# A change to a kernel

A Trainium2 kernel in raw Bass. Each change is traced through the code before it is run; then its result is given, and at the end why.

## The inputs

From the reference program:

~~~python
kernel_name = 'mk_adj_preln_d1_adj_r2_2ffb13'
_drawn_inputs = setup_inputs
def setup_inputs(seed: int=0):
    np.random.seed(seed)
    _w = jnp.asarray
    def _rec_inputs():
        import jax
        import jax.numpy as jnp
        _gk = jax.random.key(seed)
        x = -0.0001538 + 1 * jax.random.normal(jax.random.fold_in(_gk, 1), (64, 128, 384), jnp.float32)
        _a = jax.random.bernoulli(jax.random.fold_in(_gk, 2), 0.125, (64, 128, 128))
        _af = _a.astype(jnp.float32)
        _af = _af * jax.random.uniform(jax.random.fold_in(_gk, 3), (64, 128, 128), jnp.float32, 0.05, 0.999992)
        adj = _af
        return (x, adj)
    x, adj = _rec_inputs()
    def _L0_gnn_setup():
        import jax, jax.numpy as jnp
        import numpy as np
        B, N, D, H = (8, 512, 384, 12)
        HD = D // H
        def _split_heads(x):
            b, n, _ = x.shape
            return x.reshape(b, n, H, HD).transpose(0, 2, 1, 3)
        key = jax.random.key(seed)
        ks = jax.random.split(key, 10)
        input_graph = jax.random.normal(ks[0], (B, N, D), dtype=jnp.float32)
        u = jax.random.uniform(ks[1], (B, N, N), dtype=jnp.float32)
        keep = jax.random.uniform(ks[2], (B, N, N)) < 0.15
        adj = jnp.where(keep, u, 0.0)
        s = 1.0 / np.sqrt(D)
        Wq = jax.random.normal(ks[3], (D, D), dtype=jnp.float32) * s
        bq = jnp.zeros((D,), dtype=jnp.float32)
        Wk = jax.random.normal(ks[4], (D, D), dtype=jnp.float32) * s
        bk = jnp.zeros((D,), dtype=jnp.float32)
        Wv = jax.random.normal(ks[5], (D, D), dtype=jnp.float32) * s
        bv = jnp.zeros((D,), dtype=jnp.float32)
        beta = jnp.asarray(0.1, dtype=jnp.float32)
        return {'input_graph': input_graph, 'adj': adj, 'Wq': Wq, 'bq': bq, 'Wk': Wk, 'bk': bk, 'Wv': Wv, 'bv': bv, 'beta': beta}
    _L0_gnn_all = _L0_gnn_setup()
    _L0_gnn_in = {k: v for k, v in _L0_gnn_all.items() if k in ('Wq', 'bq', 'Wk', 'bk', 'Wv', 'bv', 'beta')}
    del _L0_gnn_all
    return {'x': x, 'adj': adj, 'L0_gnn_Wq': _L0_gnn_in['Wq'], 'L0_gnn_bq': _L0_gnn_in['bq'], 'L0_gnn_Wk': _L0_gnn_in['Wk'], 'L0_gnn_bk': _L0_gnn_in['bk'], 'L0_gnn_Wv': _L0_gnn_in['Wv'], 'L0_gnn_bv': _L0_gnn_in['bv'], 'L0_gnn_beta': _L0_gnn_in['beta']}
def setup_inputs(seed=0):
    import zlib
    import numpy as np
    out = dict(_drawn_inputs(seed))
    spreads = {'L0_gnn_bq': (0.0, 0.8), 'L0_gnn_bk': (0.0, 0.8), 'L0_gnn_bv': (0.0, 0.1)}
    factors = {}
    for name, (base, spread) in spreads.items():
        noise = np.random.default_rng([zlib.crc32(name.encode()), seed]).standard_normal(out[name].shape)
        drawn = base * np.exp(spread * noise) if base else spread * noise
        out[name] = jnp.asarray(drawn.astype(out[name].dtype))
    for name, factor in factors.items():
        out[name] = (out[name] * factor).astype(out[name].dtype)
    return out
~~~

## The kernel

This version passes the check below. Parts that the changes do not touch are left out, as marked.

~~~python
from contextlib import ExitStack
import concourse.bass as bass
from concourse import mybir
F32 = mybir.dt.float32
F32R = mybir.dt.float32r
ALU = mybir.AluOpType
ACT = mybir.ActivationFunctionType
HEADS = 12
GROUP = 4
EPS = 1e-5
MASKED = -9.0e15
LARGEST = 3.4028234663852886e38
TURN = -1.0
MASK_ORDER = [1, 0, 2, 3]
RING = 8
QK_UNITS = 6
STRETCH_1 = [[(0, 0, 7)], [(1, 4, 9), (2, 0, 2)], [(3, 0, 7)], [(4, 5, 9), (5, 0, 3)]]
STRETCH_2 = [[(0, 7, 9), (1, 0, 4)], [(2, 2, 9)], [(3, 7, 9), (4, 0, 5)], [(5, 3, 9)]]
STORE_1 = [[], [1], [], [4]]
STORE_2 = [[0], [], [3], []]
STORE_V = [[], [2], [], [5]]
WARM = [8, 2, 2, 3, 7]
SPLIT_ORDER = [0, 1, 2, 3, 4, 6, 5, 7, 8]
def gnn_attention(nc, x, adj, wq, bq, wk, bk, wv, bv, beta, out):
    B, N, D = x.shape
    HD = D // HEADS
    P = 128
    KC = D // P
    HC = P // HD
    NG = B // GROUP
    SCALE = float(HD) ** -0.5
    assert N == P and D % P == 0 and P % HD == 0 and KC == 3 and HC == 4 and NG == 16
    FIRST_LOOP, LAST_LOOP = 2, NG - 5
    FIRST_F = B - GROUP - 2
    x_v = x.rearrange("(g s) t d -> t g s d", s=GROUP)
    adj_v = adj.rearrange("(g s) q k -> q g s k", s=GROUP)
    with ExitStack() as ctx:
        def sb(name, shape, dt=F32):
            return ctx.enter_context(nc.sbuf_tensor(name, shape, dt))
        def pb(name, shape):
            return ctx.enter_context(nc.psum_tensor(name, shape, F32))
        def sem(name):
            return ctx.enter_context(nc.semaphore(name))
# ... lines 44 to 55 left out
        x_ring = sb("x_ring", [P, RING * GROUP * D])
# ... lines 57 to 60 left out
        xhat = sb("xhat", [P, GROUP, D])
        RUN = 2 * KC * HD
        xhat_blocks = sb("xhat_blocks", [P, 2 * HC * RUN])
        xhat_rows = nc.dram_tensor("xhat_rows", [2, P, HC * RUN], F32, kind="Internal").ap()
# ... lines 65 to 69 left out
        adj_in = [sb(f"adj_in{i}", [P, GROUP, N]) for i in range(2)]
        mask_term = sb("mask_term", [P, N])
        bias = [sb(f"bias{i}", [P, GROUP, N]) for i in range(2)]
        probs = sb("probs", [P, 2, HC, KC, N])
        v = sb("v", [P, 2, D])
        negmax = sb("negmax", [P, 2, HEADS])
        rowsum = sb("rowsum", [P, 2, HEADS])
        rinv = sb("rinv", [P, 2, HEADS])
        probsT = sb("probsT", [P, KC, HC * N])
        outT = sb("outT", [P, D])
        THREE = KC * HD
        out_blocks = sb("out_blocks", [P, D])
        out_rows = nc.dram_tensor("out_rows", [2, P, D], F32, kind="Internal").ap()
# ... lines 83 to 85 left out
        PT_ps = pb("PT_ps", [P, 2, 512])
# ... lines 87 to 93 left out
        w_first = sem("w_first")
        w_hi_ready, w_lo_dve, w_lo_pool = sem("w_hi_ready"), sem("w_lo_dve"), sem("w_lo_pool")
        bq_ready, beta_ready = sem("bq_ready"), sem("beta_ready")
        x_first = [sem(f"x_first{i}") for i in range(GROUP)]
        x_loaded = [sem(f"x_loaded{i}") for i in range(2)]
        adj_loaded = [sem(f"adj_loaded{i}") for i in range(2)]
        bn6_ready, stats_ready, eps_added, rstd_ready = sem("bn6_ready"), sem("stats_ready"), sem("eps_added"), sem("rstd_ready")
        xhat_ready, hT_in_psum = sem("xhat_ready"), sem("hT_in_psum")
# ... lines 102 to 105 left out
        qk_stored_act, qk_stored_dve = sem("qk_stored_act"), sem("qk_stored_dve")
        mask_ready, bias_ready = sem("mask_ready"), sem("bias_ready")
        v_in_psum, v_stored = sem("v_in_psum"), sem("v_stored")
        scores_in_psum, mask_begun = sem("scores_in_psum"), sem("mask_begun")
        masked_one, masked_two, masked = sem("masked_one"), sem("masked_two"), sem("masked")
        probs_ready = [sem(f"probs_ready{m}") for m in range(KC)]
        pT_in_psum = [sem(f"pT_in_psum{m}") for m in range(KC)]
        pT_stored = [sem(f"pT_stored{m}") for m in range(KC)]
        pv_done, outT_stored, out_in_psum = sem("pv_done"), sem("outT_stored"), sem("out_in_psum")
        out_rows_written, out_blocks_moved = sem("out_rows_written"), [sem(f"out_blocks_moved{i}") for i in range(2)]
        rinv_ready, normalised, y_ready = sem("rinv_ready"), sem("normalised"), sem("y_ready")
# ... lines 117 to 119 left out
        class Slot:
            def __init__(self, i, off, s):
# ... lines 122 to 130 left out
                self.O = 0 <= 4 * (n - 1) + s - 2 < B
                self.F = self.static and n >= NG
                self.L = self.O and not self.E
                self.W = self.O and not self.F
                before = 0 <= 4 * (n - 1) + s - 3 < FIRST_F
                self.moved, self.turned = [1] * before, [0] * (self.F and self.O and not self.L)
                self.between = self.A or s == GROUP - 1
                self.par = off % 2
                self.t = self.count(1)
                self.a = self.count(-1)
                self.e = self.a - 1
# ... lines 142 to 145 left out
                if self.static:
# ... lines 147 to 152 left out
                    self.norms, self.stats = [q for q in self.norms if q < B], [q for q in self.stats if q < B]
            def count(self, d):
                return 8 * self.i + (4 * (self.off + d) + self.s)
            def groups(self, d):
                return 2 * self.i + (self.off + d)
            def pairs(self, d):
                return self.i + ((self.off + d) // 2 + 1)
            def units(self, u):
                return 12 * self.i + (QK_UNITS * self.off + u)
            def stored_act(self, u):
                return 8 * self.i + (4 * self.off + (u // 3) * 2 + min(u % 3, 1) + 1)
            def stored_dve(self, u):
                return 4 * self.i + (2 * self.off + (u + 1) // 3)
            def ring(self, d, s):
                half, low = (self.off + d) // 2, (self.off + d) % 2
                return ((self.i + half) % (RING // 2)) * (2 * GROUP * D) + (low * GROUP + s) * D
            def written(self, d):
                return 4 * self.i + (2 * (self.off - 1) + (self.s - 2 - d) // 2)
            def place(self, q):
                if self.static:
                    return q % (2 * GROUP), q % (RING * GROUP) * D
                if q is self.norms[0]:
                    return self.par * GROUP + self.s, self.ring(2, self.s)
                s = self.s + 1
                return (self.par * GROUP + s) % (2 * GROUP), self.ring(2, s) if s < GROUP else self.ring(3, 0)
        def order(q):
            if isinstance(q, int) and 2 <= q // GROUP <= 3:
                return 2 * GROUP + 2 * (q % GROUP) + q // GROUP - 2
            return q
        def outT_last(m):
            return S_ps[:, m, 0:N]
        def pT_bank(z, m):
            if z.F:
                return (PT_ps[:, 0, :], G_ps[:, 0, :], G_ps[:, 1, :])[m]
            return PT_ps[:, m % 2, :]
        def started(count):
            return not isinstance(count, int) or count > 0
        def blocks_of(tile, s):
            pair = tile[:, s // 2 * HC * RUN:(s // 2 + 1) * HC * RUN]
            return pair.rearrange("p (c s k e) -> p s c k e", c=HC, s=2, k=KC)[:, s % 2, :, :, :]
        def hT_bank(z):
            return S_ps[:, 0 if z.A else z.s, 0:D]
# ... lines 195 to 217 left out
        def _(sp):
            def load_first(q):
                sp.dma_start(x_ring[:, q * D:(q + 1) * D], x[q, :, :]).then_inc(x_first[q], 16)
            def load_weights(c, w, first, last, landed):
                sp.dma_start(w_raw[:, :, c * D + first:c * D + last], w.rearrange("(k p) n -> p k n", p=P)[:, :, first:last]).then_inc(landed, 16)
            for q in range(GROUP):
                load_first(q)
            load_weights(0, wq, 0, P, w_first)
            load_weights(0, wq, P, D, w_loaded[0])
            with nc.allow_non_contiguous_dma(reason="bias columns, once"):
                sp.dma_start(bq_raw[:, :], bq.rearrange("(m p) -> p m", p=P)).then_inc(const_loaded, 16)
                sp.dma_start(bk_col[:, :], bk.rearrange("(m p) -> p m", p=P)).then_inc(const_loaded, 16)
            sp.dma_start(bv_rows[:, :], bv.rearrange("(a n) -> a n", a=1).broadcast_to([P, D])).then_inc(const_loaded, 16)
            sp.dma_start(beta_col[:, :], beta.rearrange("(a n) -> a n", a=1).broadcast_to([P, 1])).then_inc(const_loaded, 16)
            sp.dma_start(x_ring[:, GROUP * D:2 * GROUP * D].rearrange("p (s d) -> p s d", s=GROUP), x_v[:, 1, :, :]).then_inc(x_loaded[1], 16)
            load_weights(1, wk, 0, D, w_loaded[1])
            load_weights(2, wv, 0, D, w_loaded[2])
            def write_rows(pair):
                sp.dma_start(xhat_rows[pair, :, :], xhat_blocks[:, pair * HC * RUN:(pair + 1) * HC * RUN]).then_inc(rows_written[pair], 16)
            def read_blocks(pair):
                at = pair * HC * RUN
                for c in range(HC):
                    came = xhat_rows[pair, :, c * RUN:(c + 1) * RUN].rearrange("(r p) n -> p r n", r=HC)
                    goes = xhat_moved[c * HD:(c + 1) * HD, at:at + HC * RUN].rearrange("p (r n) -> p r n", r=HC)
                    sp.dma_start(goes, came).then_inc(blocks_moved[pair], 16)
            def slot(z):
                if z.W:
                    sp.wait_ge(outT_stored, z.o + 1)
                    sp.dma_start(out_rows[z.s % 2, :, :], out_blocks[:, :]).then_inc(out_rows_written, 16)
                if z.T and z.s == 0:
                    if started(z.groups(0)):
                        sp.wait_ge(bias_ready, z.count(0))
                    sp.dma_start(adj_in[(z.par + 1) % 2][:, :, :],
                                 adj_v[:, bass.ds(z.groups(1), 1), :, :].rearrange("q g s k -> q (g s) k")).then_inc(adj_loaded[(z.par + 1) % 2], 16)
                if z.s == 1 and not (z.static and z.groups(3) >= NG):
                    sp.wait_ge(stats_ready, z.count(1))
                    sp.dma_start(x_ring[:, bass.ds(z.ring(3, 0), GROUP * D)].rearrange("p (s d) -> p s d", s=GROUP),
                                 x_v[:, bass.ds(z.groups(3), 1), :, :].rearrange("t g s d -> t (g s) d")).then_inc(x_loaded[(z.par + 1) % 2], 16)
                if not (z.static and not 1 <= z.groups(0) <= NG - 3):
                    if z.s % 2 == 1:
                        sp.wait_ge(xhat_ready, order(z.count(2)) + 1)
                        write_rows(z.s // 2)
                    if z.s == 2:
                        sp.wait_ge(rows_written[0], 16 * z.groups(0))
                        read_blocks(0)
                if z.M and z.s == 0:
                    sp.wait_ge(rows_written[1], 16 * z.groups(-1))
                    read_blocks(1)
                if z.W:
                    sp.wait_ge(out_rows_written, 16 * (z.o + 1))
                    for b in range(HC):
                        came = out_rows[z.s % 2, :, b * THREE:(b + 1) * THREE].rearrange("(j p) n -> p j n", j=HC)
                        goes = out_moved[b * HD:(b + 1) * HD, z.s % 2, :].rearrange("p (j n) -> p j n", j=HC)
                        sp.dma_start(goes, came).then_inc(out_blocks_moved[z.s % 2], 16)
                for d in z.moved + z.turned:
                    sp.wait_ge(y_ready, z.o + 1 - d)
                    sp.dma_start(out[bass.ds(z.o - d, 1), :, :].rearrange("b t d -> t (b d)"),
                                 y[:, (z.s - d) % 2, :]).then_inc(out_written[(z.s - d) % 2], 16)
# ... lines 276 to 300 left out
            def weights_low(part):
                pool.wait_ge(w_hi_ready, SPLIT_ORDER.index(part) + 1)
                ws = slice(part * P, (part + 1) * P)
                nc.gpsimd.tensor_tensor(w_lo[:, :, ws], w_raw[:, :, ws], w_hi[:, :, ws].bitcast(F32), ALU.subtract).then_inc(w_lo_pool, 1)
# ... lines 305 to 323 left out
        def _(act):
# ... lines 325 to 331 left out
            def exponentials(z, m):
                e = (z.s - 1) % 2
                if m == 0:
                    act.wait_ge(masked, z.e + 1)
                    if started(z.e - 1):
                        act.wait_ge(rinv_ready, z.e - 1)
                for j in range(HC):
                    p = probs[:, e, j, m, :]
                    last = nc.scalar.activation(p, p, ACT.Exp, bias=negmax[:, e, j * KC + m:j * KC + m + 1], scale=TURN,
                                                accum_out=rowsum[:, e, m * HC + j:m * HC + j + 1])
                last.then_inc(probs_ready[m], 1)
            def store_probsT(z, m):
                act.wait_ge(pT_in_psum[m], z.e + 1)
                if (m == 0 or z.F and not z.A) and started(z.e):
                    act.wait_ge(pv_done, z.e)
                nc.scalar.copy(probsT[:, m, :], pT_bank(z, m)).then_inc(pT_stored[m], 1)
            def store_qk(z, u):
                act.wait_ge(qk_in_psum, z.units(u + 1))
                if started(z.count(-1) - z.s):
                    act.wait_ge(scores_in_psum, z.count(-1) - z.s)
                stored = qk_stored_dve if u % KC == 2 else qk_stored_act
                if u < KC:
                    nc.scalar.activation(qk[z.par][:, u, :], G_ps[:, u % 2, :], ACT.Identity, bias=bq_scaled[:, u:u + 1],
                                         scale=TURN * SCALE).then_inc(stored, 1)
                else:
                    nc.scalar.activation(qk[z.par][:, u, :], G_ps[:, u % 2, :], ACT.Identity,
                                         bias=bk_col[:, u - KC:u - KC + 1]).then_inc(stored, 1)
            def high_part(z):
                if z.M:
                    act.wait_ge(hT_ready, z.t - 11)
                else:
                    act.wait_ge(hT_in_psum, z.t + 1)
                if z.A:
                    act.wait_ge(v_in_psum, z.a + 1)
                nc.scalar.activation(h_hi[(z.par + 1) % 2][:, :, z.s * N:(z.s + 1) * N],
                                     hT_of(z).rearrange("p (k t) -> p k t", k=KC), ACT.Relu).then_inc(h_hi_stored, 1)
            def slot(z):
                if z.L:
                    act.wait_ge(third_pv, KC)
                    nc.scalar.copy(outT[:, (KC - 1) * N:], outT_last(KC - 1)).then_inc(third_outT[KC - 1], 1)
                if z.T and not z.P:
                    high_part(z)
                if z.E:
                    exponentials(z, 0)
                    exponentials(z, 1)
                    if not (z.F and not z.A):
                        store_probsT(z, 0)
                    exponentials(z, 2)
                    if z.F and not z.A:
                        store_probsT(z, 2)
                if z.P:
                    for u in STORE_1[z.s]:
                        store_qk(z, u)
                if z.M:
                    high_part(z)
                if z.E and not z.F:
                    store_probsT(z, 1)
# ... lines 389 to 411 left out
        def _(dve):
            def weights_low(part):
                dve.wait_ge(w_hi_ready, SPLIT_ORDER.index(part) + 1)
                ws = slice(part * P, (part + 1) * P)
                nc.vector.tensor_tensor(w_lo[:, :, ws], w_raw[:, :, ws], w_hi[:, :, ws].bitcast(F32), ALU.subtract).then_inc(w_lo_dve, 1)
            def moments(q, at, s):
                nc.vector.bn_stats(bn6[:, s, :], x_ring[:, bass.ds(at, D)]).then_inc(bn6_ready, 1)
# ... lines 419 to 421 left out
            def normalise(z, q):
                s, at = z.place(q)
                dve.wait_ge(rstd_ready, order(q) + 1)
                if z.X and q >= GROUP:
                    dve.wait_ge(hT_in_psum, q - 3)
                if isinstance(q, int) and q < 3 * GROUP:
                    goes, came = xhat[:, s % GROUP, :], x_ring[:, bass.ds(at, D)]
                else:
                    goes, came = blocks_of(xhat_blocks, s % GROUP), x_ring[:, bass.ds(at, D)].rearrange("p (k c e) -> p c k e", k=KC, c=HC)
                nc.vector.tensor_scalar(goes, came, meanvar[:, s, 0:1],
                                        rstd[:, s:s + 1], ALU.subtract, ALU.mult).then_inc(xhat_ready, 1)
            def transpose_blocks(z):
                if z.s % 2 == 0:
                    dve.wait_ge(blocks_moved[z.s // 2], 16 * HC * z.groups(-1))
                nc.vector.transpose(hT[:, z.s % 2, :].rearrange("p (k r e) -> p r k e", k=KC, r=HC), blocks_of(xhat_moved, z.s)).then_inc(hT_ready, 1)
# ... lines 437 to 442 left out
            def mask_terms(z):
                if z.s == 0:
                    dve.wait_ge(adj_loaded[z.par], 16 * z.pairs(0))
                if started(z.count(0)):
                    dve.wait_ge(bias_ready, z.count(0))
                nc.vector.tensor_scalar(mask_term[:, :], adj_in[z.par][:, z.s, :], 0.0, TURN * MASKED, ALU.is_le, ALU.mult).then_inc(mask_ready, 1)
# ... lines 449 to 456 left out
            def store_qk(z, u):
                dve.wait_ge(qk_in_psum, z.units(u + 1))
                if started(z.count(-1) - z.s):
                    dve.wait_ge(scores_in_psum, z.count(-1) - z.s)
                if u < KC:
                    if z.static and z.groups(0) == 1:
                        dve.wait_ge(bq_ready, 1)
                    nc.vector.tensor_scalar(qk[z.par][:, u, :], G_ps[:, u % 2, :], TURN * SCALE, bq_scaled[:, u:u + 1],
                                            ALU.mult, ALU.add).then_inc(qk_stored_dve, 1)
                else:
                    nc.vector.tensor_scalar(qk[z.par][:, u, :], G_ps[:, u % 2, :], bk_col[:, u - KC:u - KC + 1], None,
                                            ALU.add).then_inc(qk_stored_dve, 1)
            def store_outT(z):
                dve.wait_ge(pv_done, z.o + 1)
                if z.W:
                    if started(z.o):
                        dve.wait_ge(out_rows_written, 16 * z.o)
                    nc.vector.transpose(out_blocks[:, :].rearrange("p (b m d) -> p m b d", b=HC, m=KC),
                                        outT_ps.rearrange("p (m b e) -> p m b e", m=KC, b=HC)).then_inc(outT_stored, 1)
                    return
                if z.o > FIRST_F:
                    dve.wait_ge(out_in_psum, z.o - FIRST_F)
                nc.vector.tensor_copy(outT[:, :], outT_ps).then_inc(outT_stored, 1)
            def reciprocals(z):
                dve.wait_ge(probs_ready[2], z.o + 1)
                if started(z.o - 1):
                    dve.wait_ge(normalised, z.o - 1)
                nc.vector.reciprocal(rinv[:, z.s % 2, :], rowsum[:, z.s % 2, :]).then_inc(rinv_ready, 1)
            def mask(z):
                a = z.s % 2
                dve.wait_ge(bias_ready, z.a + 1)
                if started(z.a - 1):
                    dve.wait_ge(pT_in_psum[2], z.a - 1)
                dve.wait_ge(scores_in_psum, z.a + 1).then_inc(mask_begun, 1)
                for j, signal in zip(MASK_ORDER, (masked_one, masked_two, None, masked)):
                    for m in range(KC):
                        last = nc.vector.tensor_tensor_reduce(probs[:, a, j, m, :], S_ps[:, j, m * N:(m + 1) * N], bias[(z.par + 1) % 2][:, z.s, :],
                                                              1.0, LARGEST, ALU.add, ALU.min, negmax[:, a, j * KC + m:j * KC + m + 1])
                    if signal is not None:
                        last.then_inc(signal, 1)
            def quotient(z, d):
                dve.wait_ge(rinv_ready, z.o + 1 - d)
                half = (z.s - d) % 2
                if d in z.moved:
                    dve.wait_ge(out_blocks_moved[half], 16 * HC * (z.written(d) + 1))
                    came = out_moved[:, half, :]
                else:
                    dve.wait_ge(out_in_psum, z.o - FIRST_F + 1)
                    came = out_ps
                if started(z.written(d)):
                    dve.wait_ge(out_written[half], 16 * z.written(d))
                nc.vector.tensor_tensor(y[:, half, :].rearrange("p (h d) -> p h d", d=HD), came.rearrange("p (h d) -> p h d", d=HD),
                                        rinv[:, half, :].unsqueeze(2).broadcast_to([P, HEADS, HD]), ALU.mult).then_inc(normalised, 1)
            def add_bv(z):
                dve.wait_ge(v_in_psum, z.a + 1)
                if started(z.a - 1):
                    dve.wait_ge(pv_done, z.a - 1)
                nc.vector.tensor_tensor(v[:, z.s % 2, :], v_ps, bv_rows[:, :], ALU.add).then_inc(v_stored, 1)
            def store_probsT(z, m):
                dve.wait_ge(pT_in_psum[m], z.e + 1)
                dve.wait_ge(pv_done, z.e)
                nc.vector.tensor_copy(probsT[:, m, :], pT_bank(z, m)).then_inc(pT_stored[m], 1)
            def last_output(z):
                reciprocals(z)
                dve.wait_ge(out_in_psum, z.o - FIRST_F)
                for m in range(KC - 1):
                    dve.wait_ge(third_pv, m + 1)
                    nc.vector.tensor_copy(outT[:, m * N:(m + 1) * N], outT_last(m)).then_inc(third_outT[m], 1)
                dve.wait_ge(out_written[z.s % 2], 16 * z.written(0))
                dve.wait_ge(rinv_ready, z.o + 1)
                x_last = x_ring[:, z.place(z.o)[1]:z.place(z.o)[1] + D]
                for m in range(KC):
# ... lines 529 to 534 left out
            def slot(z):
# ... lines 536 to 548 left out
                    return
                if z.F and z.A:
                    mask(z)
                if z.O:
                    store_outT(z)
                if z.M:
                    transpose_blocks(z)
                for q in z.norms[:1]:
                    normalise(z, q)
                if z.O:
                    reciprocals(z)
                if z.A and not z.F:
                    mask(z)
                for d in z.moved:
                    quotient(z, d)
                if z.A:
                    add_bv(z)
                if z.F and z.A:
                    quotient(z, 0)
                    store_probsT(z, 1)
                    store_probsT(z, 2)
# ... lines 570 to 577 left out
                    weights_low(2 * KC + z.s - 1)
                for n, q in enumerate(z.stats):
                    s, at = z.place(q)
                    if z.static and q % GROUP == 0:
                        g = q // GROUP
                        dve.wait_ge(x_loaded[g % 2], 16 * ((g + 1) // 2))
                    elif not z.static and s % GROUP == 0:
                        dve.wait_ge(x_loaded[(z.par + 1) % 2], 16 * (z.i + 2))
                    moments(q, at, s)
                    if n == 0 and z.P and not first:
                        mask_terms(z)
# ... lines 589 to 606 left out
        def _(pe):
# ... lines 608 to 611 left out
            def project(z, u, first, last):
                pairs = [t for k in range(KC) for t in terms(z.par, k, slice(u * P, (u + 1) * P), slice(0, GROUP * N))]
                if first == 0:
                    if u == 0:
                        pe.wait_ge(h_lo_stored, z.count(1) - z.s)
                    if z.static and z.units(u) == 0:
                        pe.wait_ge(w_lo_dve, 1)
                    elif z.static and z.groups(0) == 0:
                        pe.wait_ge(w_lo_pool, u)
                    if u % 3 == 1:
                        if started(z.stored_dve(u - 2)):
                            pe.wait_ge(qk_stored_dve, z.stored_dve(u - 2))
                    elif started(z.stored_act(u - 2)):
                        pe.wait_ge(qk_stored_act, z.stored_act(u - 2))
                for n in range(first, last):
                    mm = nc.tensor.matmul(G_ps[:, u % 2, :], pairs[n][0], pairs[n][1], start=(n == 0), stop=(n == len(pairs) - 1))
                if last == len(pairs):
                    mm.then_inc(qk_in_psum, 1)
            def scores(z):
                if started(z.a):
                    pe.wait_ge(masked, z.a)
                    pe.wait_ge(v_stored, z.a)
                pe.wait_ge(h_lo_stored, z.t)
                if z.s == 0:
                    pe.wait_ge(qk_stored_act, z.stored_act(-2))
                ts = slice(z.s * N, (z.s + 1) * N)
                qk_a = qk[(z.par + 1) % 2]
                for m in range(KC):
                    if z.s == 0 and m == KC - 1:
                        pe.wait_ge(qk_stored_dve, z.stored_dve(-1))
                    for j in range(HC):
                        rs = slice(j * HD, (j + 1) * HD)
                        last = nc.tensor.matmul(S_ps[:, j, m * N:(m + 1) * N], qk_a[rs, m, ts], qk_a[rs, KC + m, ts],
                                                start=True, stop=True, tile_position=(j * HD, 0))
                last.then_inc(scores_in_psum, 1)
            def probs_times_v(z):
                pe.wait_ge(v_stored, z.o + 1)
                if z.F:
                    pe.wait_ge(pT_stored[0], z.o + 1)
                    if z.o > FIRST_F:
                        pe.wait_ge(normalised, z.o)
                pe.wait_ge(pT_stored[2], z.o + 1)
                for m in range(KC):
                    for j in range(HC):
                        h = j * KC + m if z.W else m * HC + j
                        last = nc.tensor.matmul(outT_ps[j * HD:(j + 1) * HD, m * N:(m + 1) * N], v[:, z.s % 2, h * HD:(h + 1) * HD],
                                                probsT[:, h // HC, h % HC * N:(h % HC + 1) * N], start=True, stop=True, tile_position=(0, j * HD))
                last.then_inc(pv_done, 1)
            def transpose_probs(z, m):
                pe.wait_ge(probs_ready[m], z.e + 1)
                if z.F:
                    last_in_ring = z.e == B - GROUP - 1
                    pe.wait_ge(pT_stored[2 if last_in_ring and m == 0 else m], z.e)
                elif m == 0 and started(z.e):
                    pe.wait_ge(pT_stored[2], z.e)
                elif m == 1 and started(z.e):
                    pe.wait_ge(outT_stored, z.e)
                elif m == 2:
                    pe.wait_ge(pT_stored[0], z.e + 1)
                for j in range(HC):
                    last = nc.tensor.transpose(pT_bank(z, m)[:, j * N:(j + 1) * N], probs[:, (z.s - 1) % 2, j, m, :], ident[:, :])
                last.then_inc(pT_in_psum[m], 1)
            def transpose_out(z):
                pe.wait_ge(outT_stored, z.o + 1)
                for m in range(KC):
                    last = nc.tensor.transpose(out_ps[:, m * N:(m + 1) * N], outT[:, m * N:(m + 1) * N], ident[:, :])
                last.then_inc(out_in_psum, 1)
            def values(z):
                pe.wait_ge(masked_one, z.a + 1)
# ... lines 681 to 684 left out
                for n, (hh, ww) in enumerate(pairs):
                    last = nc.tensor.matmul(v_ps, hh, ww, start=(n == 0), stop=(n == len(pairs) - 1))
                last.then_inc(v_in_psum, 1)
            def transpose_xhat(z):
                pe.wait_ge(xhat_ready, z.t + 1)
                if z.A:
                    pe.wait_ge(masked_two, z.a + 1)
                elif started(z.t - 3):
                    pe.wait_ge(h_lo_stored, z.t - 3)
                for k in range(KC):
                    last = nc.tensor.transpose(hT_bank(z)[:, k * N:(k + 1) * N], xhat[:, z.s, k * P:(k + 1) * P], ident[:, :])
                last.then_inc(hT_in_psum, 1)
            def warm(count):
                for _ in range(count):
                    nc.tensor.matmul(G_ps[:, 1, 0:P], ident[:, :], ident[:, :], start=True, stop=True)
            def last_output(z):
                pe.wait_ge(v_stored, z.o + 1)
                pe.wait_ge(normalised, z.o)
                for m in range(KC):
                    pe.wait_ge(pT_stored[m], z.o + 1)
                    for j in range(HC):
                        h = m * HC + j
                        last = nc.tensor.matmul(outT_last(m)[j * HD:(j + 1) * HD, :], v[:, z.s % 2, h * HD:(h + 1) * HD],
                                                probsT[:, m, j * N:(j + 1) * N], start=True, stop=True, tile_position=(0, j * HD))
                    last.then_inc(third_pv, 1)
                for m in range(KC):
                    pe.wait_ge(third_outT[m], 1)
                    nc.tensor.transpose(outT_last(m), outT[:, m * N:(m + 1) * N], ident[:, :]).then_inc(third_out, 1)
            def slot(z):
# ... lines 714 to 729 left out
                    transpose_xhat(z)
                    if z.s == GROUP - 1:
                        warm(WARM[GROUP])
                if z.O:
                    probs_times_v(z)
                if z.A:
                    scores(z)
                if z.E:
                    transpose_probs(z, 0)
                if z.P:
                    for part in STRETCH_1[z.s]:
                        project(z, *part)
# ... lines 742 to 755 left out
_INS = ['x', 'adj', 'L0_gnn_Wq', 'L0_gnn_bq', 'L0_gnn_Wk', 'L0_gnn_bk', 'L0_gnn_Wv', 'L0_gnn_bv', 'L0_gnn_beta']
def kernel(**inputs):
# ... lines 758 to 763 left out
    for name in _INS:
# ... lines 765 to 768 left out
        args.append(nc.dram_tensor(f"in_{name}_dram", a.shape, _mybir.dt.from_np(a.dtype), kind="ExternalInput").ap())
    out = nc.dram_tensor("out_0_dram", inputs["x"].shape, _mybir.dt.from_np(_np.dtype("float32")), kind="ExternalOutput").ap()
# ... lines 771 to 774 left out
~~~

## The check

Each version is built for the chip and then run in the instruction-level simulator with its race detector on. The run must end, and the outputs must be finite and agree with the reference within bounds. A version can fail by a data race, a semaphore race, a deadlock, NaN or inf, wrong values, a read of memory that it has not written, or a refusal by the build. The simulator fills memory that was never written with NaN and refuses most reads of bytes that still belong to an earlier tile.

## Change 1, to the kernel above

~~~diff
--- before.py
+++ after.py
@@ -18,7 +18,8 @@
 STRETCH_2 = [[(0, 7, 9), (1, 0, 4)], [(2, 2, 9)], [(3, 7, 9), (4, 0, 5)], [(5, 3, 9)]]
 STORE_1 = [[], [1], [], [4]]
 STORE_2 = [[0], [], [3], []]
-STORE_V = [[], [2], [], [5]]
+STORE_0 = [[], [], [2], []]
+STORE_V = [[], [], [], [5]]
 WARM = [8, 2, 2, 3, 7]
 SPLIT_ORDER = [0, 1, 2, 3, 4, 6, 5, 7, 8]
 def gnn_attention(nc, x, adj, wq, bq, wk, bk, wv, bv, beta, out):
@@ -71,6 +72,10 @@
         mask_term = sb("mask_term", [P, N])
         bias = [sb(f"bias{i}", [P, GROUP, N]) for i in range(2)]
         probs = sb("probs", [P, 2, HC, KC, N])
+        FOUR = HC * HD
+        probs_blocks = sb("probs_blocks", [P, HC * FOUR])
+        probs_rows = nc.dram_tensor("probs_rows", [2, P, HC * FOUR], F32, kind="Internal").ap()
+        probs_moved = sb("probs_moved", [P, 2, HC * FOUR])
         v = sb("v", [P, 2, D])
         negmax = sb("negmax", [P, 2, HEADS])
         rowsum = sb("rowsum", [P, 2, HEADS])
@@ -94,7 +99,7 @@
         w_first = sem("w_first")
         w_hi_ready, w_lo_dve, w_lo_pool = sem("w_hi_ready"), sem("w_lo_dve"), sem("w_lo_pool")
         bq_ready, beta_ready = sem("bq_ready"), sem("beta_ready")
-        x_first = [sem(f"x_first{i}") for i in range(GROUP)]
+        x_first = [sem(f"x_first{i}") for i in range(GROUP + 1)]
         x_loaded = [sem(f"x_loaded{i}") for i in range(2)]
         adj_loaded = [sem(f"adj_loaded{i}") for i in range(2)]
         bn6_ready, stats_ready, eps_added, rstd_ready = sem("bn6_ready"), sem("stats_ready"), sem("eps_added"), sem("rstd_ready")
@@ -109,6 +114,7 @@
         scores_in_psum, mask_begun = sem("scores_in_psum"), sem("mask_begun")
         masked_one, masked_two, masked = sem("masked_one"), sem("masked_two"), sem("masked")
         probs_ready = [sem(f"probs_ready{m}") for m in range(KC)]
+        probs_rows_written, probs_blocks_moved = sem("probs_rows_written"), [sem(f"probs_blocks_moved{i}") for i in range(2)]
         pT_in_psum = [sem(f"pT_in_psum{m}") for m in range(KC)]
         pT_stored = [sem(f"pT_stored{m}") for m in range(KC)]
         pv_done, outT_stored, out_in_psum = sem("pv_done"), sem("outT_stored"), sem("out_in_psum")
@@ -131,10 +137,13 @@
                 self.O = 0 <= 4 * (n - 1) + s - 2 < B
                 self.F = self.static and n >= NG
                 self.L = self.O and not self.E
+                self.R = self.E and not self.F
+                self.Q = self.A and self.P and not (n == NG - 1 and s == GROUP - 1)
                 self.W = self.O and not self.F
                 before = 0 <= 4 * (n - 1) + s - 3 < FIRST_F
                 self.moved, self.turned = [1] * before, [0] * (self.F and self.O and not self.L)
                 self.between = self.A or s == GROUP - 1
+                self.scores_first = False
                 self.par = off % 2
                 self.t = self.count(1)
                 self.a = self.count(-1)
@@ -160,9 +169,11 @@
             def units(self, u):
                 return 12 * self.i + (QK_UNITS * self.off + u)
             def stored_act(self, u):
-                return 8 * self.i + (4 * self.off + (u // 3) * 2 + min(u % 3, 1) + 1)
-            def stored_dve(self, u):
-                return 4 * self.i + (2 * self.off + (u + 1) // 3)
+                return 10 * self.i + (5 * self.off + max(u + 1, 0))
+            def stored_dve(self):
+                return 2 * self.i + self.off
+            def moved_before(self):
+                return 4 * self.i + (2 * (self.off - 1) + (self.s - 1) // 2)
             def ring(self, d, s):
                 half, low = (self.off + d) // 2, (self.off + d) % 2
                 return ((self.i + half) % (RING // 2)) * (2 * GROUP * D) + (low * GROUP + s) * D
@@ -184,7 +195,11 @@
         def pT_bank(z, m):
             if z.F:
                 return (PT_ps[:, 0, :], G_ps[:, 0, :], G_ps[:, 1, :])[m]
-            return PT_ps[:, m % 2, :]
+            return PT_ps[:, m - 1, :]
+        def transposed(z, m):
+            return z.e + 1 - (B - GROUP - 1 if m == 0 else 0)
+        def loads(g):
+            return 64 * (g // 2) if g % 2 == 0 else 64 * (g // 2) + 16
         def started(count):
             return not isinstance(count, int) or count > 0
         def blocks_of(tile, s):
@@ -224,13 +239,14 @@
                 load_first(q)
             load_weights(0, wq, 0, P, w_first)
             load_weights(0, wq, P, D, w_loaded[0])
+            load_first(GROUP)
             with nc.allow_non_contiguous_dma(reason="bias columns, once"):
                 sp.dma_start(bq_raw[:, :], bq.rearrange("(m p) -> p m", p=P)).then_inc(const_loaded, 16)
                 sp.dma_start(bk_col[:, :], bk.rearrange("(m p) -> p m", p=P)).then_inc(const_loaded, 16)
             sp.dma_start(bv_rows[:, :], bv.rearrange("(a n) -> a n", a=1).broadcast_to([P, D])).then_inc(const_loaded, 16)
             sp.dma_start(beta_col[:, :], beta.rearrange("(a n) -> a n", a=1).broadcast_to([P, 1])).then_inc(const_loaded, 16)
-            sp.dma_start(x_ring[:, GROUP * D:2 * GROUP * D].rearrange("p (s d) -> p s d", s=GROUP), x_v[:, 1, :, :]).then_inc(x_loaded[1], 16)
             load_weights(1, wk, 0, D, w_loaded[1])
+            sp.dma_start(x_ring[:, (GROUP + 1) * D:2 * GROUP * D].rearrange("p (s d) -> p s d", s=GROUP - 1), x_v[:, 1, 1:, :]).then_inc(x_loaded[1], 16)
             load_weights(2, wv, 0, D, w_loaded[2])
             def write_rows(pair):
                 sp.dma_start(xhat_rows[pair, :, :], xhat_blocks[:, pair * HC * RUN:(pair + 1) * HC * RUN]).then_inc(rows_written[pair], 16)
@@ -241,18 +257,15 @@
                     goes = xhat_moved[c * HD:(c + 1) * HD, at:at + HC * RUN].rearrange("p (r n) -> p r n", r=HC)
                     sp.dma_start(goes, came).then_inc(blocks_moved[pair], 16)
             def slot(z):
+                if z.R:
+                    sp.wait_ge(probs_rows_written, 16 * (z.e + 1))
+                    for c in range(HC):
+                        came = probs_rows[(z.s - 1) % 2, :, c * FOUR:(c + 1) * FOUR].rearrange("(r p) n -> p r n", r=HC)
+                        goes = probs_moved[c * HD:(c + 1) * HD, (z.s - 1) % 2, :].rearrange("p (r n) -> p r n", r=HC)
+                        sp.dma_start(goes, came).then_inc(probs_blocks_moved[(z.s - 1) % 2], 16)
                 if z.W:
                     sp.wait_ge(outT_stored, z.o + 1)
                     sp.dma_start(out_rows[z.s % 2, :, :], out_blocks[:, :]).then_inc(out_rows_written, 16)
-                if z.T and z.s == 0:
-                    if started(z.groups(0)):
-                        sp.wait_ge(bias_ready, z.count(0))
-                    sp.dma_start(adj_in[(z.par + 1) % 2][:, :, :],
-                                 adj_v[:, bass.ds(z.groups(1), 1), :, :].rearrange("q g s k -> q (g s) k")).then_inc(adj_loaded[(z.par + 1) % 2], 16)
-                if z.s == 1 and not (z.static and z.groups(3) >= NG):
-                    sp.wait_ge(stats_ready, z.count(1))
-                    sp.dma_start(x_ring[:, bass.ds(z.ring(3, 0), GROUP * D)].rearrange("p (s d) -> p s d", s=GROUP),
-                                 x_v[:, bass.ds(z.groups(3), 1), :, :].rearrange("t g s d -> t (g s) d")).then_inc(x_loaded[(z.par + 1) % 2], 16)
                 if not (z.static and not 1 <= z.groups(0) <= NG - 3):
                     if z.s % 2 == 1:
                         sp.wait_ge(xhat_ready, order(z.count(2)) + 1)
@@ -263,6 +276,19 @@
                 if z.M and z.s == 0:
                     sp.wait_ge(rows_written[1], 16 * z.groups(-1))
                     read_blocks(1)
+                if z.T and z.s == 1:
+                    if started(z.groups(0)):
+                        sp.wait_ge(bias_ready, z.count(0) - 1)
+                    sp.dma_start(adj_in[(z.par + 1) % 2][:, :, :],
+                                 adj_v[:, bass.ds(z.groups(1), 1), :, :].rearrange("q g s k -> q (g s) k")).then_inc(adj_loaded[(z.par + 1) % 2], 16)
+                if not (z.static and z.groups(3) >= NG):
+                    if z.s == 0:
+                        sp.wait_ge(stats_ready, z.count(1) + 2)
+                    sp.dma_start(x_ring[:, bass.ds(z.ring(3, z.s), D)],
+                                 x_v[:, bass.ds(z.groups(3), 1), z.s, :].rearrange("t g d -> t (g d)")).then_inc(x_loaded[(z.par + 1) % 2], 16)
+                if z.Q:
+                    sp.wait_ge(probs_ready[0], z.a + 1)
+                    sp.dma_start(probs_rows[z.s % 2, :, :], probs_blocks[:, :]).then_inc(probs_rows_written, 16)
                 if z.W:
                     sp.wait_ge(out_rows_written, 16 * (z.o + 1))
                     for b in range(HC):
@@ -340,16 +366,28 @@
                     last = nc.scalar.activation(p, p, ACT.Exp, bias=negmax[:, e, j * KC + m:j * KC + m + 1], scale=TURN,
                                                 accum_out=rowsum[:, e, m * HC + j:m * HC + j + 1])
                 last.then_inc(probs_ready[m], 1)
+            def exponentials_ahead(z):
+                act.wait_ge(masked, z.a + 1)
+                if started(z.a - 1):
+                    act.wait_ge(rinv_ready, z.a - 1)
+                if started(z.a):
+                    act.wait_ge(probs_rows_written, 16 * z.a)
+                a = z.s % 2
+                blocks = probs_blocks.rearrange("p (c j e) -> p j c e", c=HC, j=HC)
+                for j in range(HC):
+                    last = nc.scalar.activation(blocks[:, j, :, :], probs[:, a, j, 0, :].rearrange("p (c e) -> p c e", c=HC), ACT.Exp,
+                                                bias=negmax[:, a, j * KC:j * KC + 1], scale=TURN, accum_out=rowsum[:, a, j:j + 1])
+                last.then_inc(probs_ready[0], 1)
             def store_probsT(z, m):
-                act.wait_ge(pT_in_psum[m], z.e + 1)
-                if (m == 0 or z.F and not z.A) and started(z.e):
+                act.wait_ge(pT_in_psum[m], transposed(z, m))
+                if (z.F or m == 1) and started(z.e):
                     act.wait_ge(pv_done, z.e)
                 nc.scalar.copy(probsT[:, m, :], pT_bank(z, m)).then_inc(pT_stored[m], 1)
             def store_qk(z, u):
                 act.wait_ge(qk_in_psum, z.units(u + 1))
                 if started(z.count(-1) - z.s):
                     act.wait_ge(scores_in_psum, z.count(-1) - z.s)
-                stored = qk_stored_dve if u % KC == 2 else qk_stored_act
+                stored = qk_stored_dve if u == QK_UNITS - 1 else qk_stored_act
                 if u < KC:
                     nc.scalar.activation(qk[z.par][:, u, :], G_ps[:, u % 2, :], ACT.Identity, bias=bq_scaled[:, u:u + 1],
                                          scale=TURN * SCALE).then_inc(stored, 1)
@@ -372,16 +410,23 @@
                 if z.T and not z.P:
                     high_part(z)
                 if z.E:
-                    exponentials(z, 0)
+                    if z.F:
+                        exponentials(z, 0)
                     exponentials(z, 1)
-                    if not (z.F and not z.A):
+                    if z.F and z.A:
                         store_probsT(z, 0)
+                if z.P:
+                    for u in STORE_0[z.s]:
+                        store_qk(z, u)
+                if z.E:
                     exponentials(z, 2)
                     if z.F and not z.A:
                         store_probsT(z, 2)
                 if z.P:
                     for u in STORE_1[z.s]:
                         store_qk(z, u)
+                if z.Q:
+                    exponentials_ahead(z)
                 if z.M:
                     high_part(z)
                 if z.E and not z.F:
@@ -482,13 +527,15 @@
                 if started(z.o - 1):
                     dve.wait_ge(normalised, z.o - 1)
                 nc.vector.reciprocal(rinv[:, z.s % 2, :], rowsum[:, z.s % 2, :]).then_inc(rinv_ready, 1)
-            def mask(z):
+            def mask(z, banks=range(HC)):
                 a = z.s % 2
-                dve.wait_ge(bias_ready, z.a + 1)
-                if started(z.a - 1):
-                    dve.wait_ge(pT_in_psum[2], z.a - 1)
-                dve.wait_ge(scores_in_psum, z.a + 1).then_inc(mask_begun, 1)
-                for j, signal in zip(MASK_ORDER, (masked_one, masked_two, None, masked)):
+                if 0 in banks:
+                    dve.wait_ge(bias_ready, z.a + 1)
+                    if started(z.a - 1):
+                        dve.wait_ge(pT_in_psum[2], z.a - 1)
+                    dve.wait_ge(scores_in_psum, z.a + 1).then_inc(mask_begun, 1)
+                for n in banks:
+                    j, signal = MASK_ORDER[n], (masked_one, masked_two, None, masked)[n]
                     for m in range(KC):
                         last = nc.vector.tensor_tensor_reduce(probs[:, a, j, m, :], S_ps[:, j, m * N:(m + 1) * N], bias[(z.par + 1) % 2][:, z.s, :],
                                                               1.0, LARGEST, ALU.add, ALU.min, negmax[:, a, j * KC + m:j * KC + m + 1])
@@ -513,9 +560,15 @@
                     dve.wait_ge(pv_done, z.a - 1)
                 nc.vector.tensor_tensor(v[:, z.s % 2, :], v_ps, bv_rows[:, :], ALU.add).then_inc(v_stored, 1)
             def store_probsT(z, m):
-                dve.wait_ge(pT_in_psum[m], z.e + 1)
+                dve.wait_ge(pT_in_psum[m], transposed(z, m))
                 dve.wait_ge(pv_done, z.e)
                 nc.vector.tensor_copy(probsT[:, m, :], pT_bank(z, m)).then_inc(pT_stored[m], 1)
+            def transpose_probs(z):
+                dve.wait_ge(probs_blocks_moved[(z.s - 1) % 2], 64 * (z.moved_before() + 1))
+                if started(z.e):
+                    dve.wait_ge(pv_done, z.e)
+                nc.vector.transpose(probsT[:, 0, :].rearrange("p (j r e) -> p r j e", j=HC, r=HC),
+                                    probs_moved[:, (z.s - 1) % 2, :].rearrange("p (r j e) -> p r j e", r=HC, j=HC)).then_inc(pT_stored[0], 1)
             def last_output(z):
                 reciprocals(z)
                 dve.wait_ge(out_in_psum, z.o - FIRST_F)
@@ -549,20 +602,28 @@
                     return
                 if z.F and z.A:
                     mask(z)
+                if z.O and not z.F:
+                    reciprocals(z)
+                if z.O and z.scores_first:
+                    mask(z, [0, 1])
                 if z.O:
                     store_outT(z)
+                if z.O and z.scores_first:
+                    mask(z, [2, 3])
+                elif z.A and not z.F:
+                    mask(z)
                 if z.M:
                     transpose_blocks(z)
                 for q in z.norms[:1]:
                     normalise(z, q)
-                if z.O:
+                if z.F and z.O:
                     reciprocals(z)
-                if z.A and not z.F:
-                    mask(z)
                 for d in z.moved:
                     quotient(z, d)
                 if z.A:
                     add_bv(z)
+                if z.R:
+                    transpose_probs(z)
                 if z.F and z.A:
                     quotient(z, 0)
                     store_probsT(z, 1)
@@ -578,11 +639,12 @@
                     weights_low(2 * KC + z.s - 1)
                 for n, q in enumerate(z.stats):
                     s, at = z.place(q)
-                    if z.static and q % GROUP == 0:
-                        g = q // GROUP
-                        dve.wait_ge(x_loaded[g % 2], 16 * ((g + 1) // 2))
+                    if z.static and q <= GROUP + 1:
+                        dve.wait_ge(x_first[q] if q == GROUP else x_loaded[1], 16)
+                    elif z.static and q % GROUP == 0:
+                        dve.wait_ge(x_loaded[q // GROUP % 2], loads(q // GROUP))
                     elif not z.static and s % GROUP == 0:
-                        dve.wait_ge(x_loaded[(z.par + 1) % 2], 16 * (z.i + 2))
+                        dve.wait_ge(x_loaded[(z.par + 1) % 2], 64 * z.i + loads(3 + z.off))
                     moments(q, at, s)
                     if n == 0 and z.P and not first:
                         mask_terms(z)
@@ -618,9 +680,9 @@
                         pe.wait_ge(w_lo_dve, 1)
                     elif z.static and z.groups(0) == 0:
                         pe.wait_ge(w_lo_pool, u)
-                    if u % 3 == 1:
-                        if started(z.stored_dve(u - 2)):
-                            pe.wait_ge(qk_stored_dve, z.stored_dve(u - 2))
+                    if u == 1:
+                        if started(z.stored_dve()):
+                            pe.wait_ge(qk_stored_dve, z.stored_dve())
                     elif started(z.stored_act(u - 2)):
                         pe.wait_ge(qk_stored_act, z.stored_act(u - 2))
                 for n in range(first, last):
@@ -638,7 +700,7 @@
                 qk_a = qk[(z.par + 1) % 2]
                 for m in range(KC):
                     if z.s == 0 and m == KC - 1:
-                        pe.wait_ge(qk_stored_dve, z.stored_dve(-1))
+                        pe.wait_ge(qk_stored_dve, z.stored_dve())
                     for j in range(HC):
                         rs = slice(j * HD, (j + 1) * HD)
                         last = nc.tensor.matmul(S_ps[:, j, m * N:(m + 1) * N], qk_a[rs, m, ts], qk_a[rs, KC + m, ts],
@@ -646,10 +708,9 @@
                 last.then_inc(scores_in_psum, 1)
             def probs_times_v(z):
                 pe.wait_ge(v_stored, z.o + 1)
-                if z.F:
-                    pe.wait_ge(pT_stored[0], z.o + 1)
-                    if z.o > FIRST_F:
-                        pe.wait_ge(normalised, z.o)
+                if z.F and z.o > FIRST_F:
+                    pe.wait_ge(normalised, z.o)
+                pe.wait_ge(pT_stored[0], z.o + 1)
                 pe.wait_ge(pT_stored[2], z.o + 1)
                 for m in range(KC):
                     for j in range(HC):
@@ -661,13 +722,11 @@
                 pe.wait_ge(probs_ready[m], z.e + 1)
                 if z.F:
                     last_in_ring = z.e == B - GROUP - 1
-                    pe.wait_ge(pT_stored[2 if last_in_ring and m == 0 else m], z.e)
-                elif m == 0 and started(z.e):
-                    pe.wait_ge(pT_stored[2], z.e)
+                    pe.wait_ge(pT_stored[1 if last_in_ring and m == 0 else m], z.e)
                 elif m == 1 and started(z.e):
+                    pe.wait_ge(pT_stored[1], z.e)
+                elif m == 2 and started(z.e):
                     pe.wait_ge(outT_stored, z.e)
-                elif m == 2:
-                    pe.wait_ge(pT_stored[0], z.e + 1)
                 for j in range(HC):
                     last = nc.tensor.transpose(pT_bank(z, m)[:, j * N:(j + 1) * N], probs[:, (z.s - 1) % 2, j, m, :], ident[:, :])
                 last.then_inc(pT_in_psum[m], 1)
@@ -730,12 +789,12 @@
                     transpose_xhat(z)
                     if z.s == GROUP - 1:
                         warm(WARM[GROUP])
+                if z.A and z.scores_first:
+                    scores(z)
                 if z.O:
                     probs_times_v(z)
-                if z.A:
+                if z.A and not z.scores_first:
                     scores(z)
-                if z.E:
-                    transpose_probs(z, 0)
                 if z.P:
                     for part in STRETCH_1[z.s]:
                         project(z, *part)
~~~

### Trace

1. Hunks in order.
   - STORE_0 and STORE_V: unit 2 of the QK stores moves to a new ACT place.
   - New SBUF `probs_blocks` and `probs_moved`, and DRAM `probs_rows`.
   - New semaphores: a fifth `x_first`, `probs_rows_written`, `probs_blocks_moved[2]`.
   - Slot flags `R`, `Q`, `scores_first=False`; new counts `stored_act`, `stored_dve`, `moved_before`.
   - `pT_bank` outside F becomes m-1; `transposed` and `loads` are new.
   - SP: x of batch 4 loads alone. Later x loads are one batch per slot, adj moves to s=1, and probs rows go out and come back as blocks.
   - ACT: `exponentials_ahead`, and changed store waits. DVE: reordered slot, `transpose_probs`, x waits.
   - PE: new count waits, and the m=0 transpose is removed from the printed slot.

2. QK stores. ACT's order in a group is STORE_2[0]=0, STORE_1[1]=1, STORE_0[2]=2, STORE_2[2]=3, STORE_1[3]=4; unit 5 alone increments `qk_stored_dve`. `stored_act(u)` is 5n+u+1, and `stored_act(-2)` is 5n. Project u=0 reuses bank 0, whose last reader was unit 4 of the group before: 5n covers it. u=1 follows the old unit 5: `stored_dve()`=n covers it. u=4 waits 5n+3, which is unit 2. ACT stores that unit in slot 2 after `exponentials(z, 1)`, and it was projected in slot 1. At n=15, scores in slot (16,0) wait 80 and 16, which are all stores. Which engine runs STORE_V at n=0 is in left-out lines. The counts agree.

3. Is x loading on a shared semaphore safe? A DMA semaphore polled with two transfers in flight can mislead, so the sets must be separated. Group 1 gives x_loaded[1]=16, and q=5 waits 16. Group 3 is issued at n=0 after `stats_ready >= 6`, so after q=5 was read. Group 3 ends at 80 = `loads(3)`. Group 5 is issued at n=2 after stats_ready 14, past the wait for q=12 (order 9). For group 2, `loads(2)`=64; group 4 is issued after stats_ready 10, past q=8. In the loop, the old `16 * (z.i + 2)` must equal 48 for group 5, so i=1, off=0. The new value is 64+`loads(3)`=144=`loads(5)`. For off=1 it is 64+128=192=`loads(6)`. Last, group 15: 7·64+16=464=`loads(15)`. Every wait takes a complete set.

4. Can those waits deadlock? DVE's stats at (n,3) need group n+3's fourth load, issued in SP slot (n,3) before the `probs_ready[0]` wait. SP there first needs `outT_stored` and `xhat_ready`, both produced earlier in the same DVE slot. For n=0 the stats list is in left-out `__init__` lines. The `order` permutation puts 8 and 12 adjacent, and steady state implies q=16 at (1,3), which places 12 at (0,3), where the same order works. This is inference, not proof.

5. adj at s=1 waits `count(0) - 1`=4n, the same value as the old wait at s=0. It is used one group later. Closed.

6. New probs path, values. `probs_blocks` holds P_j[q, 32c+e] at (c, j, e). A row chunk of 128 goes to partitions 32c..32c+31: moved[32c+p, r, j, e] = P_j[32r+p, 32c+e]. The 32×32 transpose gives probsT[32c+e, j·128+32r+p] = P_j[32r+p, 32c+e]. This is the layout that `h % HC * N` reads. The bias column j*KC and row-sum column j match m=0. The DMAs step partitions only in dim 0 on the SBUF side.

7. Its ordering. Slot a: `mask` → masked a+1 → `exponentials_ahead` → probs_ready[0]=a+1 → SP row write → 16(a+1). Slot a+1: SP waits `16 * (z.e + 1)`, then four reads; DVE waits `64 * (moved_before()+1)`. With e=0 (n=1, s=1), moved_before=0, so 64; e=2 gives 128 on the same half; e=58 (n=15, s=3) gives 28+1=29, so 1920. All match e//2.

8. Does the write of `probs_rows[a%2]` race the reads for a-2? SP issue order does not order DMAs, as the Trainium skill's page "DMA: Bandwidth & Descriptors" says. The chain is: reads complete → DVE `transpose_probs` in slot a-1 → `mask` a → ACT ahead a → probs_ready[0] → the write. It closes. `probs_moved` half e is refilled after the chain through mask e, itself after the transpose of e-2. `probs_blocks` is overwritten only after `probs_rows_written >= 16a`.

9. Other hazards of ahead. `rowsum[a%2]` is overwritten after `rinv_ready >= a-1`, so reciprocals of a-2 are done. `mask(a)` overwrites probs[a%2, :, 0], which was read by ahead(a-2). The mask waits `pT_in_psum[2] >= a-1`, which follows probs_ready[2] from later ACT work. `probsT[:, 0]` is rewritten after `pv_done >= e`, and PE now always waits `pT_stored[0] >= o+1`. Closed.

10. PSUM banks. m=1 is now bank 0 and waits `pT_stored[1] >= e`. m=2 is bank 1 and waits `outT_stored >= e`. That follows pv_done e, which follows pT_stored[2] ≥ e, so bank 1's old reader is done. The `outT_stored` wait formerly sat on m=1 in bank 1, so it followed the bank. ACT's m=1 store takes the `pv_done` wait; the place of its m=2 store is left out.

11. The tail. Q is false at (15,3), so a=59 is handled in place at (16,0) by `exponentials(z, 0)`, making probs_ready[0] 60. `transposed(z, 0)` is 59+1-59=1. PE waits pT_stored[1] ≥ 59 for bank 0, the new occupant. Is the m=0 transpose still issued in F? The printed `if z.E: transpose_probs(z, 0)` is gone. PE slot lines before and after are left out, and `transpose_out` is also called only there. DVE runs F slots in a different order, so a separate F branch is likely but not shown. If it is absent, ACT's wait on pT_in_psum[0] hangs.

12. Deadlock round the steady slot. SP slot a starts with R, needing the write of a-1 from SP slot a-1. ACT ahead a needs that same write. `outT_stored` needs pv, which needs pT_stored[0] from DVE slot a-1. DVE's quotient of o-1 needs the out blocks, issued in SP slot a-1 after its Q; that Q needs the mask of a-1. `reciprocals`, moved forward, needs probs_ready[2] from ACT slot a-1 and quotients up to slot a-1. No cycle. `scores_first` is False, so `elif z.A and not z.F: mask(z)` runs each time.

13. Space grows by 2048+4096=6144 bytes. The Trainium skill's page "SBUF — State Buffer" gives about 208 KiB (212992) usable. Printed tiles plus inferred ones (x_ring 49152, weights 41472, qk 24576, h parts 24576, probs 12288, the rest about 50700) come to about 202750 before and 208900 after, plus small columns. The declarations are partly left out, so no firm total exists; it appears to fit with about 3 KiB left.

14. Weighing. No printed line fails. The riskiest new access is the reuse of `probs_rows`, closed by the `probs_blocks_moved` wait ahead of the next mask. Residual risks are the hidden F branch of PE, the hidden early stats lists, and tight SBUF. The forecast is that the run passes.

Verdict before the run: it passes the check (chance of passing: 77 in 100).

### Result

The version failed with a data race.

~~~text
RaceCondition: Single-core race (core 0)
WRITE(xhat) without proper synchronization with prior op READ(xhat) which is PE instruction #170, but this WRITE is only synchronized with PE instructions through #149.
Prior Instruction I-5183 :  PE Matmult wait:S[masked_two]>=2 out=[dt.float32@S_ps_set:[[2048, 128], [1, 128]]] in=[dt.float32@ident_set:[[128, 128], [1, 128]], dt.float32@xhat_set+384:[[1536, 128], [1, 128]]] start_tensor_calc=True stop_tensor_calc=True is_transpose=True tile_size=(128, 128) tile_position=(0, 0) 
Current Instruction I-2238 : DVE TensorScalarPtr wait:S[hT_in_psum]>=6 out=[dt.float32@xhat_set+384:[[1536, 128], [1, 384]]] in=[dt.float32@x_ring_set+3456:[[12288, 128], [1, 384]], dt.float32@meanvar_set+2:[[16, 128], [1, 1]], dt.float32@rstd_set+1:[[8, 128], [1, 1]]] op0=AluOpType.subtract reverse0=False op1=AluOpType.mult reverse1=False apply_transpose=False is_tensor_scalar_addr=False is_scalar_tensor_tensor=False is_tensor_tensor_scan=False negate_second_output=False  update:S[xhat_ready]++1
~~~

## Trying a fix

The DVE write is `normalise` of q = 9: `x_ring` offset 3456 is 9·384, and `hT_in_psum` 6 is q - 3. The PE read waits `masked_two` >= 2, so it is `transpose_xhat` with z.a = 1 and z.t = 9: the reader of that same `xhat` part, running before its producer. It waits `xhat_ready` >= 10, but `order(9)` is 10, so q = 9 makes count 11; count 10 is already reached by q = 12. Before, `mask` followed `normalise`, so `masked_two` covered the shortfall. The change moved `mask` ahead of `normalise(z, q)` for `z.norms[:1]`. PE must wait for `order(z.t) + 1`. Mending that count keeps the new DVE order and also covers q = 10 and 11, which need 13 and 15. SP and `rstd_ready` already use `order`.

~~~diff
--- before.py
+++ after.py
@@ -746,5 +746,5 @@
                 last.then_inc(v_in_psum, 1)
             def transpose_xhat(z):
-                pe.wait_ge(xhat_ready, z.t + 1)
+                pe.wait_ge(xhat_ready, order(z.t) + 1)
                 if z.A:
                     pe.wait_ge(masked_two, z.a + 1)
~~~

Counts 9, 11, 13 and 15 now name the productions of q = 8 to 11; for q below 8 nothing changes. DVE reaches the first `normalise` of a slot after `mask`, and the A transposes on PE likely follow `scores`, so no cycle shows: `normalise` waits only for older transposes and `rstd_ready`. No space is added. The risk is a later fault hidden by this one, chiefly in PE's left-out tail. Chance of passing: 85 in 100.

The patched version deadlocked.

~~~text
DeadlockException: Deadlock detected!
simulate(): machine quiescent with 8 timeline(s) still parked — deadlock:
  Core 0: DVE waits for SP, SP waits for DVE.
  The program has branches, so an instruction said to be still to come may never run.
  Core 0: DVE is stuck at I-2334 (BNStats, kernel.py:463): x_loaded0 (Sem118) is 112 and must be >= 128. SP I-123 (DMACopy, kernel.py:287) would add 16, but comes 1 instruction after I-122, where SP is stuck; 4 more instructions would add to it.
  Core 0: SP is stuck at I-122 (DMACopy, kernel.py:252): xhat_ready (Sem126) is 15 and must be >= 16. DVE I-2345 (TensorScalarPtr, kernel.py:476) would add 1, but comes 7 instructions after I-2334, where DVE is stuck; 48 more instructions would add to it.
[cut]
~~~

### A second try, on top of the first

The `xhat` race is gone; a deadlock that it hid now shows. DVE is at the stats of q = 16 in slot (1, 3): `x_loaded0` 112 is three completed sets of group 4 short of one load, since `loads(4)` is 128 after 64 for group 2. SP, in its slot (1, 3), waits `xhat_ready` >= `order(15) + 1` = 16 for `write_rows(1)`, ahead of that fourth load. At n = 1 the normalisation of q = 15 is the second of the slot, and by the message it comes after the stuck `BNStats`. Each side waits for the other. The change set this off: it split the x load over four slots and put it behind `write_rows`. The load depends on neither `write_rows` nor `read_blocks`, so its block can precede them; this leaves the order of DVE alone.

~~~diff
--- before.py
+++ after.py
@@ -267,4 +267,9 @@
                     sp.wait_ge(outT_stored, z.o + 1)
                     sp.dma_start(out_rows[z.s % 2, :, :], out_blocks[:, :]).then_inc(out_rows_written, 16)
+                if not (z.static and z.groups(3) >= NG):
+                    if z.s == 0:
+                        sp.wait_ge(stats_ready, z.count(1) + 2)
+                    sp.dma_start(x_ring[:, bass.ds(z.ring(3, z.s), D)],
+                                 x_v[:, bass.ds(z.groups(3), 1), z.s, :].rearrange("t g d -> t (g d)")).then_inc(x_loaded[(z.par + 1) % 2], 16)
                 if not (z.static and not 1 <= z.groups(0) <= NG - 3):
                     if z.s % 2 == 1:
@@ -282,9 +287,4 @@
                     sp.dma_start(adj_in[(z.par + 1) % 2][:, :, :],
                                  adj_v[:, bass.ds(z.groups(1), 1), :, :].rearrange("q g s k -> q (g s) k")).then_inc(adj_loaded[(z.par + 1) % 2], 16)
-                if not (z.static and z.groups(3) >= NG):
-                    if z.s == 0:
-                        sp.wait_ge(stats_ready, z.count(1) + 2)
-                    sp.dma_start(x_ring[:, bass.ds(z.ring(3, z.s), D)],
-                                 x_v[:, bass.ds(z.groups(3), 1), z.s, :].rearrange("t g d -> t (g d)")).then_inc(x_loaded[(z.par + 1) % 2], 16)
                 if z.Q:
                     sp.wait_ge(probs_ready[0], z.a + 1)
~~~

In slot (1, 3) SP now issues the fourth load after waits only on earlier slots and on `outT_stored`, which DVE reaches before its stats. The `stats_ready` wait at s = 0 now precedes `read_blocks(1)`, but its count belongs to stats of the group before, so no new cycle shows. Semaphore totals and the separation of the load sets stay. What remains is a later fault in the loop or in the left-out tail. Chance of passing: 77 in 100.

The patched version passed the check.

The run confirms both mends together; the patched version was not run on a chip. The patch cures both faults and keeps the change: `write_rows`, `read_blocks` and the adj load only come behind the x load in SP's issue order. In the second cause, "three completed sets of group 4" should be three of its four loads: 64 + 48 = 112. That the A transposes follow `scores` was a guess at left-out lines, marked likely. That q = 9 is the first normalisation of slot (1, 1) also rests on left-out lines, those that fill `z.norms`.

## Why change 1 failed

Two rules decide the case, both from the code's counts. A wait for a producer must reach that producer's count in the order of production, unless another wait already covers it. `xhat_ready` rises in the permuted order, and before the change `masked_two` made up for the short count, since a mask implied that slot's first normalisation.

The second is that an in-order engine must not put a wait ahead of a load when that wait can be met only after the load's consumer. DVE needs all four loads of group 4 before it goes on to normalise q = 15, and SP held the last load behind that very normalisation. Before the change the whole group went out as one DMA at `z.s == 1`, ahead of `write_rows` in its slot, so no load of it was left for slot (1, 3).

A chip would be harmed by the first fault: the Trainium skill's overview of the architecture says engines run in parallel and are ordered only by semaphores, so batch 9 can use stale rows (not run). The second is an unsatisfiable pair of waits, which a chip would meet as a hang (not run).

The trace in hindsight. No step compared the moved `mask(z)` with `transpose_xhat`. Step 1 listed "DVE: reordered slot", and step 12 checked that reorder only for deadlock, not for what `masked_two` had been guarding. SP's `order(z.count(2)) + 1` was a hint that plain counts do not hold for these batches; step 4 used `order` for the loads but never set it beside `pe.wait_ge(xhat_ready, z.t + 1)`.

Step 4 looked at the very load that deadlocked, and is false in saying that `outT_stored` and `xhat_ready` are "both produced earlier in the same DVE slot". That holds once each slot makes only its own `norms[0]`, but at (1, 3) the count of 16 needs q = 15, which is normalised after the stats that need the load. The step took group 1 for the steady state, though `order` puts q = 11 before q = 15. Step 12's "No cycle" speaks of the steady slot only, so it did not reach slot (1, 3).

Step 14 is false in saying that no printed line fails, and its "riskiest new access", `probs_rows`, was not the risky one. The left-out F branch raised in step 11 stopped neither failing run, and the patched version ended without a change there.

To carry over. When a change moves one operation ahead of another on an engine, take each semaphore the moved operation increments and check whether its waiters were also relying on the work it now precedes; recount their other waits with any permuted issue order. When a load moves behind a wait, check in the first and permuted groups too that its consumer does not come before the work that meets that wait.
